# A change to a kernel

A Trainium2 kernel in raw Bass. Each change is traced through the code before it is run; then its result is given, and at the end why.

## The inputs

From the reference program:

~~~python
kernel_name = 'mk_seq_postln_d1_jaxref_r8_1ee1c7'
~~~

The reference program's inputs, by name, type and shape:

~~~text
L0_attn_x: float32 [16, 256, 128]
L0_attn_Wq: float32 [128, 128]
L0_attn_Wk: float32 [128, 128]
L0_attn_Wv: float32 [128, 128]
L0_attn_Wo: float32 [128, 128]
L0_attn_bo: float32 [128]
L0_ffn_ln1_g: float32 [128]
L0_ffn_ln1_b: float32 [128]
L0_ffn_ln2_g: float32 [128]
L0_ffn_ln2_b: float32 [128]
L0_ffn_wq: float32 [128, 128]
L0_ffn_bq: float32 [128]
L0_ffn_wk: float32 [128, 128]
L0_ffn_bk: float32 [128]
L0_ffn_wv: float32 [128, 128]
L0_ffn_bv: float32 [128]
L0_ffn_wo: float32 [128, 128]
L0_ffn_bo: float32 [128]
L0_ffn_gate_w: float32 [128, 8]
L0_ffn_gate_b: float32 [8]
L0_ffn_w1: float32 [8, 128, 512]
L0_ffn_b1: float32 [8, 512]
L0_ffn_w2: float32 [8, 512, 128]
L0_ffn_b2: float32 [8, 128]
~~~

## The kernel

This version passes the check below. Parts that the changes do not touch are left out, as marked.

~~~python
from contextlib import ExitStack
import concourse.bass as bass
from concourse import mybir
F32 = mybir.dt.float32
BF16 = mybir.dt.bfloat16
U32 = mybir.dt.uint32
I32 = mybir.dt.int32
ALU = mybir.AluOpType
ACT = mybir.ActivationFunctionType
AX = mybir.AxisListType
P = 128
B, S, D = 16, 256, 128
H, HD = 16, 8
HH = H // 2
BLK = S // P
JOBS = 2 * B
E, F = 8, 512
# ... lines 18 to 27 left out
ROW = 2 * D + 4
TOKEN_AT = 2 * D
REGION = TOK + P
TILES = TOK // P + E - 1
NOWHERE = 1 << 20
def layer_of(job):
    return 0 if job < B else 1
# ... lines 35 to 40 left out
        for par in range(2):
# ... lines 42 to 45 left out
        for par in range(2):
# ... lines 47 to 58 left out
def hold(eng, sem, value):
    eng.wait_ge(sem, value)
    if not isinstance(value, int):
        eng.sem_inc(HOLDS[eng.engine], 1)
def is_job(k):
    return 0 <= k < JOBS
def seq_postln_kernel(nc, x, Wq, Wk, Wv, Wo, bo, ln1_g, ln1_b, ln2_g, ln2_b, wq, bq, wk, bk, wv, bv,
                      wo, bo1, gate_w, gate_b, w1, b1, w2, b2, out):
    with ExitStack() as ctx:
        def sb(name, shape, dt=F32):
            return ctx.enter_context(nc.sbuf_tensor(name, shape, dt))
        def psum(name, shape):
            return ctx.enter_context(nc.psum_tensor(name, shape, F32))
        def sem(name):
            return ctx.enter_context(nc.semaphore(name))
        parts_dram = nc.dram_tensor("parts_dram", [2, 2 * TERMS, HD, H, S], BF16).ap()
        x1_dram = nc.dram_tensor("x1_dram", [B, S, D], F32).ap()
        rows_dram = nc.dram_tensor("rows_dram", [E * REGION + P, ROW], F32).ap()
# ... lines 77 to 80 left out
        below_b = sb("below_b", [P, P], BF16)
        ones_b = sb("ones_b", [P, P], BF16)
# ... lines 83 to 90 left out
        ln2_all = sb("ln2_all", [P, 2, D])
        gate_w_sb = sb("gate_w_sb", [P, E])
        gate_b_all = sb("gate_b_all", [P, E])
        rev = sb("rev", [P, E])
        expert_no = sb("expert_no", [P, E])
        region_at = sb("region_at", [P, E])
# ... lines 97 to 104 left out
        xin = sb("xin", [P, 2, BLK, D])
        xres = sb("xres", [P, 2, BLK, D])
        xhat = sb("xhat", [P, BLK, D])
# ... lines 108 to 113 left out
        negmax = sb("negmax", [P, 2, HH, BLK])
        m_rest = sb("m_rest", [P, HH * BLK])
        m_parts = sb("m_parts", [P, TERMS, HH * BLK], BF16)
        m_rows = sb("m_rows", [TERMS * HH * BLK, 2, P], BF16)
        probs = sb("probs", [P, 2, UNITS[1], 512])
        oT = sb("oT", [P, 2, S])
        rden = sb("rden", [P, 2, BLK, HH])
        o = sb("o", [P, BLK, D])
        ooT = sb("ooT", [P, S])
        xb = sb("xb", [P, BLK, D])
        y = sb("y", [P, BLK, D])
        st_in = sb("st_in", [P, BLK, 6])
        mv_in = sb("mv_in", [P, BLK, 2])
        ve_in = sb("ve_in", [P, BLK])
        rstd_in = sb("rstd_in", [P, BLK])
        st_y = sb("st_y", [P, BLK, 6])
        mv_y = sb("mv_y", [P, BLK, 2])
        ve_y = sb("ve_y", [P, BLK])
        rstd_y = sb("rstd_y", [P, BLK])
        yn = sb("yn", [P, 2, BLK, D])
        yg = sb("yg", [P, BLK, D])
        rows = sb("rows", [P, 2, BLK, ROW])
        token_no = sb("token_no", [P, BLK])
        part_no = sb("part_no", [P, 1])
        hnT = sb("hnT", [P, S])
        logits = sb("logits", [P, BLK, E])
# ... lines 140 to 150 stand in the diff
        pad_u = sb("pad_u", [P, E], U32)
        count_i = sb("count_i", [P, E], I32)
        tiles_f = sb("tiles_f", [P, E])
# ... lines 154 to 165 left out
        tT = sb("tT", [P, 3, D])
# ... lines 167 to 176 left out
        ps_acc = [psum(f"ps_acc{b}", [P, 512]) for b in range(2)]
        ps_mv = psum("ps_mv", [P, 512])
        ps_x = psum("ps_x", [P, 512])
# ... lines 180 to 188 left out
        x1_out = [sem(f"x1_out{p}") for p in range(2)]
        rows_out = [sem(f"rows_out{p}") for p in range(2)]
# ... lines 191 to 207 left out
        x_turned = sem("x_turned")
# ... lines 209 to 228 left out
        y_rstd = sem("y_rstd")
        y_normed = sem("y_normed")
        in_stats = sem("in_stats")
        in_moments = sem("in_moments")
        in_var = sem("in_var")
        in_rstd = sem("in_rstd")
        xhat_ready = sem("xhat_ready")
        y_gained = sem("y_gained")
        rows_ready = sem("rows_ready")
        hn_turned = sem("hn_turned")
        hnT_ready = sem("hnT_ready")
        gated = sem("gated")
        logits_read = sem("logits_read")
        route_step = sem("route_step")
# ... lines 243 to 248 stand in the diff
        t_turned = sem("t_turned")
        tT_ready = sem("tT_ready")
        mid_scored = sem("mid_scored")
# ... lines 252 to 257 left out
        z_moments = sem("z_moments")
        z_var = sem("z_var")
        z_rstd = sem("z_rstd")
# ... lines 261 to 268 stand in the diff
        block = ctx.enter_context(nc.Block())
        @block.sync
        def _(sp):
            def load_input(i, par, n, d):
                k, g, p = n + d, i + (par + d) // 2, (par + d) % 2
                if k >= 2:
                    hold(sp, x_turned, 2 * i + par + d - 1)
                if layer_of(k) == 0:
                    src = x[2 * g + p]
                else:
                    hold(sp, x1_out[p], 16 * (g - B // 2 + 1))
                    src = x1_dram[2 * g + p - B]
                sp.dma_start(xin[:, p], src.rearrange("(b p) f -> p b f", p=P)).then_inc(xin_in[p], 16)
# ... lines 282 to 298 left out
            def load_ops(i, par, n, d, hf):
# ... lines 300 to 306 left out
                heads = slice(hf * HH, (hf + 1) * HH)
# ... lines 308 to 320 left out
            def store_x1(i, par, n):
                g, p = i + (par - 1) // 2, (par - 1) % 2
                hold(sp, y_normed, 2 * i + par)
                sp.dma_start(x1_dram[2 * g + p].rearrange("(b p) f -> p b f", p=P), yn[:, p]).then_inc(x1_out[p], 16)
# ... lines 325 to 330 left out
            for t, v in enumerate((bq, bk)):
                sp.dma_start(bqk[:, t:t + 1], v.unsqueeze(1)).then_inc(consts_in, 16)
            for t, v in enumerate((ln1_g, ln1_b)):
                sp.dma_start(ln1[:, t:t + 1], v.unsqueeze(1)).then_inc(consts_in, 16)
            sp.dma_start(bv_all[:], bv.partition_broadcast(P)).then_inc(consts_in, 16)
            for t, v in enumerate((ln2_g, ln2_b)):
                sp.dma_start(ln2_all[:, t], v.partition_broadcast(P)).then_inc(consts_in, 16)
            sp.dma_start(gate_w_sb[:], gate_w).then_inc(consts_in, 16)
            sp.dma_start(gate_b_all[:], gate_b.partition_broadcast(P)).then_inc(consts_in, 16)
# ... lines 340 to 360 left out
        def _(pe):
            def max_unit(i, par, n, hf, u):
# ... lines 363 to 390 left out
                last.then_inc(max_scored, 1)
            def exp_unit(i, par, n, hf, u):
# ... lines 393 to 412 left out
                last.then_inc(exp_scored, 1)
            def probs_v(i, par, n, d, hf, g):
# ... lines 415 to 429 left out
                for w in range(4):
# ... lines 431 to 437 left out
                    last = nc.tensor.matmul(ps_acc[hf][32 * w:32 * w + 32, q0:S], v_aug[:, p, kb, h, :], rhs,
                                            start=(g == 0), stop=(g == 3), skip_group_check=True)
                if g == 3:
                    last.then_inc(pv_done, 1)
            def turn_max(i, par, n, d, hf):
# ... lines 443 to 448 left out
                nc.tensor.matmul(ps_mv[0:TERMS * HH * BLK, 0:P], m_parts[:].rearrange("p t h -> p (t h)"), ident_b[:],
                                 start=True, stop=True, skip_group_check=True).then_inc(m_turned, 1)
            def score_v(i, par, n):
# ... lines 452 to 456 left out
                for blk in range(BLK):
                    last = nc.tensor.matmul(ps_mv[:, blk * P:(blk + 1) * P], xT[:, p, blk * P:(blk + 1) * P],
                                            w_in[:, layer_of(k), 2], start=True, stop=True, skip_group_check=True)
                last.then_inc(v_scored, 1)
            def turn_x(i, par, n):
# ... lines 462 to 466 left out
                else:
                    pe.wait_ge(xhat_ready, job - B + 1)
# ... lines 469 to 471 left out
                if is_job(n - 2) and layer_of(n - 2) == 1:
                    pe.wait_ge(logits_read, job - 5 - B + 1)
                for blk in range(BLK):
                    last = nc.tensor.transpose(ps_x[:, blk * P:(blk + 1) * P], src[:, blk, :], ident[:])
                last.then_inc(x_turned, 1)
            def score_qk(i, par, n):
                k, p = n + 3, (par + 3) % 2
                pe.wait_ge(xT_ready, 2 * i + par + 4)
                for t in range(2):
                    last = nc.tensor.matmul(ps_x[:, t * S:(t + 1) * S], w_in[:, layer_of(k), t], xT[:, p],
                                            start=(t == 0), stop=(t == 1), skip_group_check=True)
                last.then_inc(qk_scored, 1)
            def turn_o(i, par, n, d, hf):
                job = 2 * i + par + d
                pe.wait_ge(acc_copied, 2 * job + hf + 1)
                for blk in range(BLK):
                    last = nc.tensor.transpose(ps_acc[hf][:, blk * P:(blk + 1) * P], oT[:, hf, blk * P:(blk + 1) * P], ident[:])
                last.then_inc(o_turned, 1)
            def turn_oo(i, par, n):
                pe.wait_ge(o_ready, 2 * (2 * i + par))
                for blk in range(BLK):
                    last = nc.tensor.transpose(ps_acc[1][:, blk * P:(blk + 1) * P], o[:, blk, :], ident[:])
                last.then_inc(oo_turned, 1)
            def project(i, par, n):
                pe.wait_ge(ooT_ready, 2 * i + par)
                for blk in range(BLK):
                    last = nc.tensor.matmul(ps_acc[1][:, blk * P:(blk + 1) * P], ooT[:, blk * P:(blk + 1) * P],
                                            w_out[:, layer_of(n - 1)], start=True, stop=True, skip_group_check=True)
                last.then_inc(projected, 1)
            def turn_hn(i, par, n):
                pe.wait_ge(rows_ready, 2 * i + par - 1 - B)
                if is_job(n + 2):
                    pe.wait_ge(qk_rested, 2 * i + par + 3)
                if n - 3 >= B:
                    pe.wait_ge(slots_ready, 2 * i + par - 2 - B)
                for blk in range(BLK):
                    last = nc.tensor.transpose(ps_x[:, blk * P:(blk + 1) * P], rows[:, par, blk, 0:D], ident[:])
                last.then_inc(hn_turned, 1)
            def gate(i, par, n):
                pe.wait_ge(hnT_ready, 2 * i + par - 1 - B)
                for blk in range(BLK):
                    last = nc.tensor.matmul(ps_x[:, blk * E:(blk + 1) * E], hnT[:, blk * P:(blk + 1) * P], gate_w_sb[:],
                                            start=True, stop=True, skip_group_check=True)
                last.then_inc(gated, 1)
            def rank(i, par, n):
# ... lines 517 to 526 stand in the diff
                units = max(UNITS[layer_of(k)] for k in (n, n + 1) if is_job(k)) if is_job(n) or is_job(n + 1) else 8
                for u in range(units):
                    if is_job(n + 1) and u < UNITS[layer_of(n + 1)]:
# ... lines 530 to 560 left out
                    if u == 5 and hf == 0 and is_job(n - 1):
                        project(i, par, n)
                    if u == 4 and hf == 1 and is_job(n + 3):
# ... lines 564 to 570 stand in the diff
                step(i, par, n, 1)
            run_slots(pe, slot)
            pe.wait_ge(plan_ready, 1)
            pe.wait_ge(experts_in, 16 * 2 * E)
            pe.wait_ge(bias_rows_in, 16 * 2 * TERMS)
            def turn_t(i, t):
# ... lines 577 to 579 left out
                nc.tensor.transpose(ps_x[:, 0:P], trow[:, t % 6, 0:D], ident[:]).then_inc(t_turned, 1)
            def mid_t(i, t, number):
                e = pe.value_load(tile_e_i[0:1, bass.ds(number, 1)], min_val=0, max_val=E - 1)
# ... lines 583 to 586 left out
                nc.tensor.matmul(bank[:], ones_b[0:TERMS, :], b1_parts[:, bass.ds(e * F, F)], start=True, stop=False,
                                 skip_group_check=True)
                nc.tensor.matmul(bank[:], tT[:, t % 3], w1_sb[:, bass.ds(e * F, F)], start=False, stop=True,
                                 skip_group_check=True).then_inc(mid_scored, 1)
            def turn_mid(i, t):
# ... lines 592 to 595 left out
                for c in range(FC):
                    last = nc.tensor.transpose(bank[:, c * P:(c + 1) * P], mid[:, t % 3, c * P:(c + 1) * P], ident[:])
                last.then_inc(mid_turned, 1)
            def y_t(i, t, number):
# ... lines 600 to 603 left out
                nc.tensor.matmul(ps_mv[:, 0:D], ones_b[0:TERMS, :], b2_parts[:, bass.ds(e * D, D)], start=True, stop=False,
                                 skip_group_check=True)
                for c in range(FC):
                    last = nc.tensor.matmul(ps_mv[:, 0:D], midT[:, t % 3, c * P:(c + 1) * P],
                                            w2_sb[:, bass.ds(e * F + c * D, D)], start=False, stop=(c == FC - 1),
                                            skip_group_check=True)
                last.then_inc(y_scored, 1)
# ... lines 611 to 622 left out
        def _(act):
# ... lines 624 to 638 left out
            def copy_xT(i, par, n):
                k, p = n + 3, (par + 3) % 2
                job = 2 * i + par + 3
                act.wait_ge(x_turned, job + 1)
                if k >= 2:
                    act.wait_ge(v_scored, job - 1)
                if layer_of(k) == 0:
                    ins = nc.scalar.activation(xT[:, p], ps_x[:, 0:S], ACT.Copy)
                else:
                    ins = nc.scalar.activation(xT[:, p], ps_x[:, 0:S], ACT.Identity, bias=ln1[:, 1:2], scale=ln1[:, 0:1])
                ins.then_inc(xT_ready, 1)
            def first_qk(i, par, n):
# ... lines 651 to 660 left out
                ins.then_inc(qk_first, 1)
# ... lines 662 to 665 left out
            def copy_acc(i, par, n, d, hf):
# ... lines 667 to 671 left out
                nc.scalar.activation(oT[:, hf], ps_acc[hf][:, 0:S], ACT.Copy).then_inc(acc_copied, 1)
            def copy_ooT(i, par, n):
# ... lines 674 to 676 left out
                nc.scalar.activation(ooT[:], ps_acc[1][:, 0:S], ACT.Copy).then_inc(ooT_ready, 1)
            def copy_hnT(i, par, n):
                act.wait_ge(hn_turned, 2 * i + par - 1 - B)
                if n - 3 >= B:
                    act.wait_ge(gated, 2 * i + par - 2 - B)
                nc.scalar.activation(hnT[:], ps_x[:, 0:S], ACT.Copy).then_inc(hnT_ready, 1)
# ... lines 683 to 716 left out
            def copy_tT(i, t):
# ... lines 718 to 720 left out
                nc.scalar.activation(tT[:, t % 3], ps_x[:, 0:P], ACT.Copy).then_inc(tT_ready, 1)
# ... lines 722 to 734 left out
        def _(dve):
            def reduce_unit(i, par, n, hf, u):
# ... lines 737 to 743 left out
                if l == 1 or u < 4:
                    blk = u // 4 if l == 1 else 1
                    h = 2 * (u % 4)
                    dst, src = negmax[:, hf, h:h + 2, blk], ps_max[u % 2][:].rearrange("p (a s) -> p a s", a=2)
                else:
                    h = 4 * (u - 4)
                    dst, src = negmax[:, hf, h:h + 4, 0], ps_max[u % 2][:].rearrange("p (a s) -> p a s", a=4)
                nc.vector.tensor_reduce(dst, src, AX.X, ALU.max, negate=True).then_inc(max_reduced, 1)
            def rest_qk(i, par, n):
                k, p = n + 3, (par + 3) % 2
                job = 2 * i + par + 3
                dve.wait_ge(qk_first, job + 1)
                if k >= 1:
                    dve.wait_ge(qk_split, job)
                if layer_of(k) == 0:
                    ins = nc.vector.tensor_tensor(rest[:], ps_x[:].rearrange("p (t s) -> p t s", t=2), parts[:, p, 0:6:5],
                                                  ALU.subtract)
                else:
                    for t in range(2):
                        ins = nc.vector.scalar_tensor_tensor(out=rest[:, t], in0=ps_x[:, t * S:(t + 1) * S],
                                                             scalar=bqk[:, t:t + 1], in1=parts[:, p, 5 * t],
                                                             op0=ALU.add, op1=ALU.subtract)
                ins.then_inc(qk_rested, 1)
            def copy_v(i, par, n):
                k, p = n + 1, (par + 1) % 2
                job = 2 * i + par + 1
                dve.wait_ge(v_scored, job + 1)
                if k >= 2:
                    dve.wait_ge(pv_done, 2 * (job - 1))
                for blk in range(BLK):
                    src = ps_mv[:, blk * P:(blk + 1) * P].rearrange("p (w a d) -> p w a d", w=HH, a=2)
                    for a in range(2):
                        dst = v_aug[:, p, blk, a:H:2, 16 * a:16 * a + HD]
                        if layer_of(k) == 0:
                            ins = nc.vector.tensor_copy(dst, src[:, :, a])
                        else:
                            ins = nc.vector.tensor_tensor(dst, src[:, :, a],
# ... lines 781 to 792 stand in the diff
                nc.vector.tensor_tensor(o[:, :, hf * HH * HD:(hf + 1) * HH * HD].rearrange("p b (h c) -> p b h c", h=HH),
                                        heads[:, :, :, 0:HD],
                                        rden[:, hf].unsqueeze(3).to_broadcast([P, BLK, HH, HD]),
                                        ALU.mult).then_inc(o_ready, 1)
            def add_residual(i, par, n):
                job = 2 * i + par - 1
# ... lines 799 to 806 stand in the diff
            def y_statistics(i, par, n):
                job = 2 * i + par - 1
                dve.wait_ge(y_ready, job + 1)
                if n >= 2:
                    dve.wait_ge(y_moments, job)
# ... lines 812 to 832 stand in the diff
                ins.then_inc(y_normed, 1)
            def input_statistics(i, par, n):
                k, p = n + 3, (par + 3) % 2
                job = 2 * i + par + 3 - B
                dve.wait_ge(xin_in[p], 16 * (i + (par + 3) // 2 + 1))
                if k > B:
                    dve.wait_ge(in_moments, job)
# ... lines 840 to 903 stand in the diff
            nc.vector.memset(v_aug[:], 0.0).then_inc(zeros_ready, 1)
            dve.wait_ge(zeros_ready, 1)
            for a in range(2):
                ins = nc.vector.memset(v_aug[:, :, :, a:H:2, 16 * a + HD:16 * a + HD + 1].rearrange("p j b h c -> p (j b) h c"), 1.0)
            ins.then_inc(zeros_ready, 1)
            dve.wait_ge(biases_in, 32)
            step_no = 0
            for src, dst in ((b1_in, b1_bf), (b2_in, b2_bf)):
                for t in range(TERMS):
                    nc.vector.tensor_copy(dst[:, t], src[:, t]).then_inc(bias_split, 1)
                    step_no += 1
                    dve.wait_ge(bias_split, step_no)
                    if t < TERMS - 1:
                        nc.vector.tensor_tensor(src[:, t + 1], src[:, t], dst[:, t], ALU.subtract).then_inc(bias_split, 1)
# ... lines 918 to 947 stand in the diff
            dve.wait_ge(consts_in, 16 * N_CONSTS)
            run_slots(dve, slot)
            plan = [0]
            def chained(ins):
                ins.then_inc(plan_step, 1)
                plan[0] += 1
# ... lines 954 to 962 stand in the diff
            chained(nc.vector.tensor_copy(ends[:, 0], count_i[:]))
            for t, by in enumerate((1, 2, 4)):
                nc.vector.tensor_copy(ends[:, t + 1, 0:by], ends[:, t, 0:by])
                chained(nc.vector.tensor_tensor(ends[:, t + 1, by:E], ends[:, t, by:E], ends[:, t, 0:E - by], ALU.add))
            chained(nc.vector.tensor_tensor(starts[:], ends[:, 3], ends[:, 0], ALU.subtract))
            ends_b = ends[:, 3].unsqueeze(1).to_broadcast(per_tile)
            starts_b = starts[:].unsqueeze(1).to_broadcast(per_tile)
            nc.vector.tensor_tensor(past[:], tile_no[:], ends_b, ALU.is_ge)
            chained(nc.vector.tensor_tensor(mine[:], tile_no[:], starts_b, ALU.is_ge))
            nc.vector.tensor_tensor(row_terms[:], tile_no[:], starts_b, ALU.subtract)
            chained(nc.vector.tensor_tensor(mine[:], mine[:], past[:], ALU.subtract))
            chained(nc.vector.tensor_scalar(row_terms[:], row_terms[:], float(P), None, ALU.mult))
            chained(nc.vector.tensor_tensor(row_terms[:], row_terms[:], region_at[:].unsqueeze(1).to_broadcast(per_tile), ALU.add))
            nc.vector.tensor_copy(over[:], past[:, :, E - 1])
            chained(nc.vector.tensor_tensor(row_terms[:], row_terms[:], mine[:], ALU.mult))
            nc.vector.tensor_reduce(tile_row[:], row_terms[:], AX.X, ALU.add)
            chained(nc.vector.tensor_tensor(mine[:], mine[:], expert_no[:].unsqueeze(1).to_broadcast(per_tile), ALU.mult))
# ... lines 980 to 990 left out
            def add_t(i, t):
# ... lines 992 to 995 left out
                nc.vector.tensor_tensor(z[:, r], ps_mv[:, 0:D], trow[:, t % 6, D:2 * D], ALU.add).then_inc(z_ready, 1)
# ... lines 997 to 1000 left out
            def out_t(i, t):
# ... lines 1002 to 1005 left out
                nc.vector.tensor_scalar(zout[:, r], z[:, r], zmv[:, r, 0:1], zrstd[:, r:r + 1],
                                        ALU.subtract, ALU.mult).then_inc(z_out, 1)
# ... lines 1008 to 1016 left out
        def _(pool):
# ... lines 1018 to 1028 left out
            def split_max(i, par, n, d, hf):
# ... lines 1030 to 1039 left out
                nc.gpsimd.tensor_tensor(m_rest[:], src, m_parts[:, 0], ALU.subtract).then_inc(m_step, 1)
# ... lines 1041 to 1043 left out
                nc.gpsimd.tensor_tensor(m_parts[:, 2], m_rest[:], m_parts[:, 1], ALU.subtract).then_inc(m_split, 1)
            def third_qk(i, par, n):
                p = (par + 2) % 2
                hold(pool, qk_second, 2 * i + par + 3)
                nc.gpsimd.tensor_tensor(parts[:, p, 2:4], rest[:], parts[:, p, 1:5:3], ALU.subtract).then_inc(qk_split, 1)
            def add_bias(i, par, n):
                hold(pool, xres_in[par], 16 * (i + 1))
                if n >= 1:
                    hold(pool, y_ready, 2 * i + par)
                nc.gpsimd.tensor_tensor(xb[:], xres[:, par], bo_all[:, layer_of(n)].unsqueeze(1).to_broadcast([P, BLK, D]),
                                        ALU.add).then_inc(xb_ready, 1)
# ... lines 1055 to 1069 stand in the diff
                hold(pool, y_ready, job + B + 1)
                if n - 3 >= B:
# ... lines 1072 to 1090 stand in the diff
                n_const[0] += 1
                hold(pool, consts_ready, n_const[0])
            made(nc.gpsimd.memset(ones_b[:], 1.0))
            made(nc.gpsimd.affine_select(out=ident_b[:], in_=ones_b[:], compare_op=ALU.is_equal, fill=0.0, base=0,
                                         pattern=[[1, P]], channel_multiplier=-1))
            made(nc.gpsimd.tensor_copy(ident[:], ident_b[:]))
            made(nc.gpsimd.affine_select(out=below_b[:], in_=ones_b[:], compare_op=ALU.is_gt, fill=0.0, base=0,
                                         pattern=[[1, P]], channel_multiplier=-1))
            made(nc.gpsimd.tensor_scalar(causal_b[:], below_b[:], MASKED, None, ALU.mult))
            made(nc.gpsimd.memset(zero_rows[:], 0.0))
            made(nc.gpsimd.memset(minus_half[:], -0.5))
# ... lines 1102 to 1108 stand in the diff
            made(nc.gpsimd.memset(pad_rows[:], 0.0))
            made(nc.gpsimd.iota(pad_rows[:, TOKEN_AT:TOKEN_AT + 1].bitcast(I32), [[0, 1]], base=NOWHERE, channel_multiplier=0))
            assert n_const[0] == CONST_STEPS
            nc.gpsimd.dma_start(b1_in[:, 0], b1.rearrange("e (c f) -> (e c) f", f=P)).then_inc(biases_in, 16)
            nc.gpsimd.dma_start(b2_in[:, 0], b2).then_inc(biases_in, 16)
            nc.gpsimd.dma_start(rows_dram[E * REGION:E * REGION + P], pad_rows[:]).then_inc(tail_out, 16)
            zero_fill = nc.gpsimd.to_reg(0.0)
            for r in range(2):
                nc.gpsimd.memset(rows[:, r, :, TOKEN_AT:ROW], 0.0)
            hold(pool, consts_in, 16 * N_CONSTS)
            def step(i, par, n, hf):
                for u in range(8):
# ... lines 1121 to 1123 left out
                        if hf == 1 and is_job(n + 1):
                            split_max(i, par, n, 1, 0)
                    if u == 1 and hf == 0 and is_job(n + 2):
# ... lines 1127 to 1141 stand in the diff
                    hold(pool, bias_split, 10)
                    for t in range(TERMS):
                        nc.gpsimd.dma_start(b1_parts[t:t + 1, :], b1_bf[:, t]).then_inc(bias_rows_in, 16)
                        nc.gpsimd.dma_start(b2_parts[t:t + 1, :], b2_bf[:, t]).then_inc(bias_rows_in, 16)
# ... lines 1146 to 1151 stand in the diff
                nc.gpsimd.indirect_dma_start(
                    out=rows_dram, out_offset=bass.IndirectOffsetOnAxis(ap=pad_u[:, e:e + 1], axis=0),
                    in_=pad_rows[:], in_offset=None).then_inc(pads_out, 16)
            def deviation_t(i, t):
                r = t % 3
                hold(pool, z_moments, 6 * i + t + 1)
                nc.gpsimd.tensor_scalar(zve[:, r:r + 1], zmv[:, r, 1:2], EPS, None, ALU.add).then_inc(z_var, 1)
                hold(pool, z_var, 6 * i + t + 1)
                nc.gpsimd.tensor_tensor(zrstd[:, r:r + 1], zve[:, r:r + 1], minus_half[:, 0:1], ALU.pow).then_inc(z_rstd, 1)
            def scatter_t(i, t):
                r = t % 3
                hold(pool, z_out, 6 * i + t + 1)
                nc.gpsimd.indirect_dma_start(
                    out=out_rows, out_offset=bass.IndirectOffsetOnAxis(ap=trow[:, t % 6, TOKEN_AT:TOKEN_AT + 1].bitcast(U32), axis=0),
                    in_=zout[:, r], in_offset=None, bounds_check=TOK - 1, oob_is_err=False).then_inc(out_out[r], 16)
# ... lines 1167 to 1173 left out
        def _(sp):
# ... lines 1175 to 1179 left out
            def load_t(i, t):
# ... lines 1181 to 1183 left out
                sp.dma_start(trow[:, t % 6], rows_dram[bass.ds(at_row, P)]).then_inc(trow_in[t % 6], 16)
# ... lines 1185 to 1211 left out
~~~

## The check

Each version is built for the chip and then run in the instruction-level simulator with its race detector on. The run must end, and the outputs must be finite and agree with the reference within bounds. A version can fail by a data race, a semaphore race, a deadlock, NaN or inf, wrong values, a read of memory that it has not written, or a refusal by the build. The simulator fills memory that was never written with NaN and refuses most reads of bytes that still belong to an earlier tile. The race detector takes semaphore waits and drains, with what follows from them, as order. Queue order serves between TensorE's matmuls and transposes, except in the row-tile case below; on another engine it does not order a compute instruction's write after an earlier compute instruction's read, whatever the distance. It also counts as data races, when nothing orders them, two engines on one PSUM bank and 32-partition quadrant, reads included; two matmuls from different row tiles of one tiling mode into one bank and quadrant; and two Pool instructions in which different Q7 cores both read or both write the same 16 partitions, the cores being counted from each operand's start partition. A wait on an engine's compute instruction covers its earlier compute instructions. Most reads of SBUF or PSUM bytes last written under another tensor's name are refused, padding included.

## Change 1, to the kernel above

~~~diff
--- before.py
+++ after.py
@@ -140,11 +140,9 @@
         top = sb("top", [P, BLK])
         is_top = sb("is_top", [P, BLK, E])
         first = sb("first", [P, BLK])
-        onehot = sb("onehot", [P, BLK, E])
         onehot_b = sb("onehot_b", [P, BLK, E], BF16)
-        base = sb("base", [P, 3, E])
+        base = sb("base", [P, E])
         at = sb("at", [P, BLK, E])
-        slot_f = sb("slot_f", [P, BLK])
         slot_u = sb("slot_u", [P, 2, BLK], U32)
         pad_rows = sb("pad_rows", [P, ROW])
         pad_at = sb("pad_at", [P, E])
@@ -243,6 +241,7 @@
         onehot_ready = sem("onehot_ready")
         ranked = sem("ranked")
         rank_step = sem("rank_step")
+        base_moved = sem("base_moved")
         slots_ready = sem("slots_ready")
         plan_step = sem("plan_step")
         plan_ready = sem("plan_ready")
@@ -261,8 +260,8 @@
         z_out = sem("z_out")
         for e in (nc.vector, nc.gpsimd, nc.sync):
             HOLDS[e.engine] = sem(f"holds{len(HOLDS) % 3}")
-        ROUTE_STEPS = 4
-        RANK_STEPS = 5
+        ROUTE_STEPS = 3
+        RANK_STEPS = 2
         N_CONSTS = 8 + 2 + 2 + 3 + 2 + 2
         CONST_STEPS = 16
         PLAN_STEPS = 17
@@ -517,10 +516,13 @@
                 pe.wait_ge(onehot_ready, 2 * i + par - 1 - B)
                 if is_job(n + 3):
                     pe.wait_ge(qk_rested, 2 * i + par + 4)
-                rhs = onehot_b[:].rearrange("p b e -> p (b e)")
-                nc.tensor.matmul(ps_x[:, 0:BLK * E], below_b[:], rhs, start=True, stop=True, skip_group_check=True)
-                nc.tensor.matmul(ps_x[:, BLK * E:2 * BLK * E], ones_b[:], rhs, start=True, stop=True,
-                                 skip_group_check=True).then_inc(ranked, 1)
+                nc.tensor.matmul(ps_x[:, 0:BLK * E], below_b[:], onehot_b[:].rearrange("p b e -> p (b e)"),
+                                 start=True, stop=False, skip_group_check=True)
+                nc.tensor.matmul(ps_x[:, E:BLK * E], ones_b[:], onehot_b[:, 0], start=False, stop=True, skip_group_check=True)
+                for blk in range(BLK):
+                    last = nc.tensor.matmul(ps_x[:, BLK * E:(BLK + 1) * E], ones_b[:], onehot_b[:, blk],
+                                            start=(blk == 0), stop=(blk == BLK - 1), skip_group_check=True)
+                last.then_inc(ranked, 1)
             pe.wait_ge(consts_in, 16 * N_CONSTS)
             pe.wait_ge(consts_ready, CONST_STEPS)
             def step(i, par, n, hf):
@@ -564,7 +566,7 @@
                         score_qk(i, par, n)
                     if u == 6 and hf == 0 and is_job(n - 2) and layer_of(n - 2) == 1:
                         gate(i, par, n)
-                    if u == 7 and hf == 1 and is_job(n - 2) and layer_of(n - 2) == 1:
+                    if u == 5 and hf == 1 and is_job(n - 2) and layer_of(n - 2) == 1:
                         rank(i, par, n)
             def slot(i, par, n):
                 step(i, par, n, 0)
@@ -781,12 +783,15 @@
                                                           bv_all[:].rearrange("p (w a d) -> p w a d", w=HH, a=2)[:, :, a],
                                                           ALU.add)
                 ins.then_inc(v_ready, 1)
-            def normalise_o(i, par, n, d, hf):
-                k = n + d
+            def invert_denominators(i, par, n, d, hf):
                 job = 2 * i + par + d
                 dve.wait_ge(o_turned, 2 * job + hf + 1)
                 heads = ps_acc[hf][:, 0:S].rearrange("p (b h c) -> p b h c", b=BLK, h=HH)
                 nc.vector.reciprocal(rden[:, hf], heads[:, :, :, HD]).then_inc(den_inverted, 1)
+            def scale_o(i, par, n, d, hf):
+                k = n + d
+                job = 2 * i + par + d
+                heads = ps_acc[hf][:, 0:S].rearrange("p (b h c) -> p b h c", b=BLK, h=HH)
                 dve.wait_ge(den_inverted, 2 * job + hf + 1)
                 if hf == 0 and k >= 1:
                     dve.wait_ge(oo_turned, job)
@@ -799,8 +804,9 @@
                 dve.wait_ge(projected, job + 1)
                 dve.wait_ge(xb_ready, job + 1)
                 if n >= 2:
-                    dve.wait_ge(y_normed, job)
-                    if layer_of(n - 2) == 1:
+                    if layer_of(n - 2) == 0:
+                        dve.wait_ge(y_normed, job)
+                    else:
                         dve.wait_ge(y_gained, job - B)
                 nc.vector.tensor_tensor(y[:], ps_acc[1][:, 0:S].rearrange("p (b f) -> p b f", b=BLK), xb[:],
                                         ALU.add).then_inc(y_ready, 1)
@@ -812,21 +818,17 @@
                 for blk in range(BLK):
                     ins = nc.vector.bn_stats(st_y[:, blk], y[:, blk])
                 ins.then_inc(y_stats, 1)
-                if n >= 2:
-                    dve.wait_ge(y_normed, job)
+            def y_mean_var(i, par, n):
+                job = 2 * i + par - 1
                 hold(dve, y_stats, job + 1)
                 for blk in range(BLK):
                     ins = nc.vector.bn_aggr(mv_y[:, blk], st_y[:, blk])
                 ins.then_inc(y_moments, 1)
             def normalise_y(i, par, n):
                 g, p = i + (par - 1) // 2, (par - 1) % 2
-                job = 2 * i + par - 1
-                dve.wait_ge(y_rstd, job + 1)
+                dve.wait_ge(y_rstd, 2 * i + par)
                 if n >= 3:
-                    if layer_of(n - 3) == 0:
-                        dve.wait_ge(x1_out[p], 16 * g)
-                    else:
-                        dve.wait_ge(y_gained, job - 1 - B)
+                    dve.wait_ge(x1_out[p], 16 * g)
                 for blk in range(BLK):
                     ins = nc.vector.tensor_scalar(yn[:, p, blk], y[:, blk], mv_y[:, blk, 0:1], rstd_y[:, blk:blk + 1],
                                                   ALU.subtract, ALU.mult)
@@ -840,64 +842,60 @@
                 for blk in range(BLK):
                     ins = nc.vector.bn_stats(st_in[:, blk], xin[:, p, blk])
                 ins.then_inc(in_stats, 1)
+            def input_mean_var(i, par, n):
+                k = n + 3
+                job = 2 * i + par + 3 - B
                 if k > B:
                     dve.wait_ge(xhat_ready, job)
                 hold(dve, in_stats, job + 1)
                 for blk in range(BLK):
                     ins = nc.vector.bn_aggr(mv_in[:, blk], st_in[:, blk])
                 ins.then_inc(in_moments, 1)
-            def normalise_input(i, par, n):
-                k, p = n + 3, (par + 3) % 2
-                job = 2 * i + par + 3
-                dve.wait_ge(in_rstd, job - B + 1)
-                if k > B:
-                    dve.wait_ge(x_turned, job)
-                for blk in range(BLK):
-                    ins = nc.vector.tensor_scalar(xhat[:, blk], xin[:, p, blk], mv_in[:, blk, 0:1], rstd_in[:, blk:blk + 1],
-                                                  ALU.subtract, ALU.mult)
-                ins.then_inc(xhat_ready, 1)
-            def route(i, par, n):
+            def route(i, par, n, step):
                 job = 2 * i + par - 2 - B
-                steps = ROUTE_STEPS * job
-                dve.wait_ge(gated, job + 1)
-                nc.vector.tensor_tensor(logits[:], ps_x[:, 0:BLK * E].rearrange("p (b e) -> p b e", b=BLK),
-                                        gate_b_all[:].unsqueeze(1).to_broadcast([P, BLK, E]), ALU.add).then_inc(logits_read, 1)
-                dve.wait_ge(logits_read, job + 1)
-                nc.vector.tensor_reduce(top[:], logits[:], AX.X, ALU.max).then_inc(route_step, 1)
-                dve.wait_ge(route_step, steps + 1)
-                nc.vector.tensor_tensor(is_top[:], logits[:], top[:].unsqueeze(2).to_broadcast([P, BLK, E]),
-                                        ALU.is_equal).then_inc(route_step, 1)
-                dve.wait_ge(route_step, steps + 2)
-                nc.vector.tensor_tensor(is_top[:], is_top[:], rev[:].unsqueeze(1).to_broadcast([P, BLK, E]),
-                                        ALU.mult).then_inc(route_step, 1)
-                dve.wait_ge(route_step, steps + 3)
-                nc.vector.tensor_reduce(first[:], is_top[:], AX.X, ALU.max).then_inc(route_step, 1)
-                dve.wait_ge(route_step, steps + 4)
-                for dst in (onehot, onehot_b):
-                    ins = nc.vector.tensor_tensor(dst[:], rev[:].unsqueeze(1).to_broadcast([P, BLK, E]),
-                                                  first[:].unsqueeze(2).to_broadcast([P, BLK, E]), ALU.is_equal)
-                ins.then_inc(onehot_ready, 1)
-            def place(i, par, n):
+                if step == 0:
+                    dve.wait_ge(gated, job + 1)
+                    if n - 3 >= B:
+                        dve.wait_ge(route_step, ROUTE_STEPS * job)
+                    nc.vector.tensor_tensor(logits[:], ps_x[:, 0:BLK * E].rearrange("p (b e) -> p b e", b=BLK),
+                                            gate_b_all[:].unsqueeze(1).to_broadcast([P, BLK, E]), ALU.add).then_inc(logits_read, 1)
+                    return
+                if step == 1:
+                    dve.wait_ge(logits_read, job + 1)
+                    ins = nc.vector.tensor_reduce(top[:], logits[:], AX.X, ALU.max)
+                else:
+                    dve.wait_ge(route_step, ROUTE_STEPS * job + step - 1)
+                if step == 2:
+                    for blk in range(BLK):
+                        ins = nc.vector.scalar_tensor_tensor(out=is_top[:, blk], in0=logits[:, blk], scalar=top[:, blk:blk + 1],
+                                                             in1=rev[:], op0=ALU.is_equal, op1=ALU.mult)
+                if step == 3:
+                    ins = nc.vector.tensor_reduce(first[:], is_top[:], AX.X, ALU.max)
+                if step < 4:
+                    ins.then_inc(route_step, 1)
+                else:
+                    if n - 3 >= B:
+                        dve.wait_ge(rank_step, RANK_STEPS * job)
+                    nc.vector.tensor_tensor(onehot_b[:], rev[:].unsqueeze(1).to_broadcast([P, BLK, E]),
+                                            first[:].unsqueeze(2).to_broadcast([P, BLK, E]), ALU.is_equal).then_inc(onehot_ready, 1)
+            def place(i, par, n, step):
                 job = 2 * i + par - 2 - B
-                steps = RANK_STEPS * job
-                ranks = ps_x[:, 0:BLK * E].rearrange("p (b e) -> p b e", b=BLK)
-                counts = ps_x[:, BLK * E:2 * BLK * E].rearrange("p (b e) -> p b e", b=BLK)
-                dve.wait_ge(ranked, job + 1)
-                nc.vector.tensor_tensor(base[:, 1], base[:, 0], counts[:, 0], ALU.add).then_inc(rank_step, 1)
-                dve.wait_ge(rank_step, steps + 1)
-                nc.vector.tensor_tensor(base[:, 2], base[:, 1], counts[:, 1], ALU.add)
-                nc.vector.tensor_tensor(at[:], ranks, base[:, 0:2], ALU.add).then_inc(rank_step, 1)
-                dve.wait_ge(rank_step, steps + 2)
-                nc.vector.tensor_copy(base[:, 0], base[:, 2])
-                nc.vector.tensor_tensor(at[:], at[:], onehot[:], ALU.mult).then_inc(rank_step, 1)
-                dve.wait_ge(rank_step, steps + 3)
-                nc.vector.tensor_reduce(slot_f[:], at[:], AX.X, ALU.add).then_inc(rank_step, 1)
-                dve.wait_ge(rank_step, steps + 4)
-                if n - 4 >= B:
-                    dve.wait_ge(rows_out[par], 32 * (i - B // 2 - 1))
-                nc.vector.tensor_copy(slot_u[:, par], slot_f[:]).then_inc(rank_step, 1)
-                dve.wait_ge(rank_step, steps + 5)
-                nc.vector.tensor_copy(at[:, 0, 0:2], slot_f[:]).then_inc(slots_ready, 1)
+                if step == 0:
+                    dve.wait_ge(ranked, job + 1)
+                    if n - 3 >= B:
+                        dve.wait_ge(base_moved, job)
+                    nc.vector.tensor_tensor(at[:], ps_x[:, 0:BLK * E].rearrange("p (b e) -> p b e", b=BLK),
+                                            base[:].unsqueeze(1).to_broadcast([P, BLK, E]), ALU.add).then_inc(rank_step, 1)
+                    nc.vector.tensor_tensor(base[:], base[:], ps_x[:, BLK * E:(BLK + 1) * E], ALU.add).then_inc(base_moved, 1)
+                if step == 1:
+                    dve.wait_ge(rank_step, RANK_STEPS * job + 1)
+                    nc.vector.tensor_tensor(at[:], at[:], onehot_b[:], ALU.mult).then_inc(rank_step, 1)
+                if step == 2:
+                    dve.wait_ge(rank_step, RANK_STEPS * job + 2)
+                    if n - 4 >= B:
+                        dve.wait_ge(rows_out[par], 32 * (i - B // 2 - 1))
+                    with nc.allow_low_precision(reason="whole numbers, one of them not zero"):
+                        nc.vector.tensor_reduce(slot_u[:, par], at[:], AX.X, ALU.add).then_inc(slots_ready, 1)
             for r in range(4):
                 for t, pair_of_bf16 in enumerate((0, 0x3F803F80)):
                     nc.vector.memset(qk_ops[:, r, t].rearrange("p h s -> p (h s)").bitcast(U32), pair_of_bf16)
@@ -918,30 +916,44 @@
                         step_no += 1
                         dve.wait_ge(bias_split, step_no)
             def step(i, par, n, hf):
+                routed = is_job(n - 2) and layer_of(n - 2) == 1
                 for u in range(8):
+                    if u in (6, 7) and hf == 1 and routed:
+                        place(i, par, n, u - 6)
                     if is_job(n + 1) and u < UNITS[layer_of(n + 1)]:
                         reduce_unit(i, par, n, hf, u)
-                    if u == 0 and hf == 1 and is_job(n - 1):
-                        add_residual(i, par, n)
-                        y_statistics(i, par, n)
-                    if u == 0 and hf == 1 and is_job(n + 3) and layer_of(n + 3) == 1:
-                        normalise_input(i, par, n)
-                    if u == 2 and hf == 0 and is_job(n - 1):
-                        normalise_o(i, par, n, -1, 1)
-                    if u == 3 and hf == 0 and is_job(n + 1):
-                        copy_v(i, par, n)
-                    if u == 3 and hf == 1 and is_job(n):
-                        normalise_o(i, par, n, 0, 0)
-                    if u == 5 and hf == 1 and is_job(n - 1):
-                        normalise_y(i, par, n)
-                    if u == 5 and hf == 0 and is_job(n + 3) and layer_of(n + 3) == 1:
-                        input_statistics(i, par, n)
-                    if u == 4 and hf == 1 and is_job(n + 3):
-                        rest_qk(i, par, n)
-                    if u == 7 and hf == 0 and is_job(n - 2) and layer_of(n - 2) == 1:
-                        route(i, par, n)
-                    if u == 7 and hf == 1 and is_job(n - 2) and layer_of(n - 2) == 1:
-                        place(i, par, n)
+                    if hf == 0:
+                        if u == 2 and is_job(n - 1):
+                            invert_denominators(i, par, n, -1, 1)
+                        if u == 3 and is_job(n - 1):
+                            scale_o(i, par, n, -1, 1)
+                        if u == 3 and is_job(n + 1):
+                            copy_v(i, par, n)
+                        if u == 4 and is_job(n + 3) and layer_of(n + 3) == 1:
+                            input_statistics(i, par, n)
+                        if u == 5 and is_job(n + 3) and layer_of(n + 3) == 1:
+                            input_mean_var(i, par, n)
+                        if u == 7 and routed:
+                            route(i, par, n, 0)
+                    else:
+                        if u == 0 and is_job(n - 1):
+                            add_residual(i, par, n)
+                        if u == 1 and is_job(n - 1):
+                            y_statistics(i, par, n)
+                        if u == 2 and is_job(n - 1):
+                            y_mean_var(i, par, n)
+                        if u == 3 and is_job(n):
+                            invert_denominators(i, par, n, 0, 0)
+                        if u == 4 and is_job(n + 3):
+                            rest_qk(i, par, n)
+                        if u == 4 and is_job(n):
+                            scale_o(i, par, n, 0, 0)
+                        if u == 5 and is_job(n - 1) and layer_of(n - 1) == 0:
+                            normalise_y(i, par, n)
+                        if u < 4 and routed:
+                            route(i, par, n, u + 1)
+                        if u == 7 and routed:
+                            place(i, par, n, 2)
             def slot(i, par, n):
                 step(i, par, n, 0)
                 step(i, par, n, 1)
@@ -954,9 +966,9 @@
                 dve.wait_ge(plan_step, plan[0])
             dve.wait_ge(slots_ready, B)
             per_tile = [P, TILES, E]
-            chained(nc.vector.tensor_scalar(pad_at[:], base[:, 0], part_no[:], None, ALU.add))
+            chained(nc.vector.tensor_scalar(pad_at[:], base[:], part_no[:], None, ALU.add))
             chained(nc.vector.tensor_copy(pad_u[:], pad_at[:]))
-            chained(nc.vector.tensor_tensor(tiles_f[:], base[:, 0], region_at[:], ALU.subtract))
+            chained(nc.vector.tensor_tensor(tiles_f[:], base[:], region_at[:], ALU.subtract))
             chained(nc.vector.tensor_scalar(tiles_f[:], tiles_f[:], float(P - 1), None, ALU.add))
             chained(nc.vector.tensor_copy(count_i[:], tiles_f[:]))
             chained(nc.vector.tensor_scalar(count_i[:], count_i[:], 7, None, ALU.arith_shift_right))
@@ -1055,15 +1067,25 @@
             def y_deviation(i, par, n):
                 job = 2 * i + par - 1
                 hold(pool, y_moments, job + 1)
+                if n - 2 >= B:
+                    hold(pool, rows_ready, job - B)
                 nc.gpsimd.tensor_scalar(ve_y[:], mv_y[:, :, 1], EPS, None, ALU.add).then_inc(y_var, 1)
                 hold(pool, y_var, job + 1)
                 nc.gpsimd.tensor_tensor(rstd_y[:], ve_y[:], minus_half[:], ALU.pow).then_inc(y_rstd, 1)
-            def input_deviation(i, par, n):
+            def normalise_input(i, par, n):
                 job = 2 * i + par + 3 - B
                 hold(pool, in_moments, job + 1)
                 nc.gpsimd.tensor_scalar(ve_in[:], mv_in[:, :, 1], EPS, None, ALU.add).then_inc(in_var, 1)
                 hold(pool, in_var, job + 1)
                 nc.gpsimd.tensor_tensor(rstd_in[:], ve_in[:], minus_half[:], ALU.pow).then_inc(in_rstd, 1)
+                hold(pool, in_rstd, job + 1)
+                if n + 3 > B:
+                    hold(pool, x_turned, job + B)
+                p = (par + 3) % 2
+                for blk in range(BLK):
+                    ins = nc.gpsimd.tensor_scalar(xhat[:, blk], xin[:, p, blk], mv_in[:, blk, 0:1], rstd_in[:, blk:blk + 1],
+                                                  ALU.subtract, ALU.mult)
+                ins.then_inc(xhat_ready, 1)
             def make_rows(i, par, n):
                 g, p = i + (par - 1) // 2, (par - 1) % 2
                 job = 2 * i + par - 1 - B
@@ -1072,19 +1094,24 @@
                     hold(pool, rows_out[p], 32 * (g - B // 2))
                 nc.gpsimd.tensor_tensor(rows[:, p, :, D:2 * D], y[:], xres[:, p], ALU.add)
                 nc.gpsimd.tensor_copy(rows[:, p, :, TOKEN_AT].bitcast(I32), token_no[:])
-                hold(pool, y_normed, job + B + 1)
-                nc.gpsimd.tensor_tensor(yg[:], yn[:, p], ln2_all[:, 0].unsqueeze(1).to_broadcast([P, BLK, D]),
-                                        ALU.mult).then_inc(y_gained, 1)
+                for blk in range(BLK):
+                    ins = nc.gpsimd.scalar_tensor_tensor(out=yg[:, blk], in0=y[:, blk], scalar=mv_y[:, blk, 0:1],
+                                                         in1=ln2_all[:, 0], op0=ALU.subtract, op1=ALU.mult)
+                ins.then_inc(y_gained, 1)
                 hold(pool, y_gained, job + 1)
                 nc.gpsimd.tensor_scalar(token_no[:], token_no[:], float(S), None, ALU.add)
-                nc.gpsimd.tensor_tensor(rows[:, p, :, 0:D], yg[:], ln2_all[:, 1].unsqueeze(1).to_broadcast([P, BLK, D]),
-                                        ALU.add).then_inc(rows_ready, 1)
+                hold(pool, y_rstd, job + B + 1)
+                for blk in range(BLK):
+                    ins = nc.gpsimd.scalar_tensor_tensor(out=rows[:, p, blk, 0:D], in0=yg[:, blk], scalar=rstd_y[:, blk:blk + 1],
+                                                         in1=ln2_all[:, 1], op0=ALU.mult, op1=ALU.add)
+                ins.then_inc(rows_ready, 1)
             def scatter_rows(i, par, n):
-                hold(pool, slots_ready, 2 * i + par - 1 - B)
+                p = (par - 3) % 2
+                hold(pool, slots_ready, 2 * i + par - 2 - B)
                 for blk in range(BLK):
                     nc.gpsimd.indirect_dma_start(
-                        out=rows_dram, out_offset=bass.IndirectOffsetOnAxis(ap=slot_u[:, par, blk:blk + 1], axis=0),
-                        in_=rows[:, par, blk, :], in_offset=None).then_inc(rows_out[par], 16)
+                        out=rows_dram, out_offset=bass.IndirectOffsetOnAxis(ap=slot_u[:, p, blk:blk + 1], axis=0),
+                        in_=rows[:, p, blk, :], in_offset=None).then_inc(rows_out[p], 16)
             n_const = [0]
             def made(ins):
                 ins.then_inc(consts_ready, 1)
@@ -1102,7 +1129,7 @@
             made(nc.gpsimd.iota(rev[:], [[-1, E]], base=E, channel_multiplier=0, allow_small_or_imprecise_dtypes=True))
             made(nc.gpsimd.iota(expert_no[:], [[1, E]], base=0, channel_multiplier=0, allow_small_or_imprecise_dtypes=True))
             made(nc.gpsimd.iota(region_at[:], [[REGION, E]], base=0, channel_multiplier=0, allow_small_or_imprecise_dtypes=True))
-            made(nc.gpsimd.tensor_copy(base[:, 0], region_at[:]))
+            made(nc.gpsimd.tensor_copy(base[:], region_at[:]))
             made(nc.gpsimd.iota(token_no[:], [[P, BLK]], base=0, channel_multiplier=1, allow_small_or_imprecise_dtypes=True))
             made(nc.gpsimd.tensor_copy(part_no[:], token_no[:, 0:1]))
             made(nc.gpsimd.iota(tile_no[:], [[1, TILES], [0, E]], base=0, channel_multiplier=0, allow_small_or_imprecise_dtypes=True))
@@ -1127,15 +1154,15 @@
                         third_qk(i, par, n)
                     if is_job(n) and layer_of(n) == 0 and u < UNITS[0]:
                         mask_unit(i, par, n, hf, u)
-                    if u == 0 and hf == 1 and is_job(n - 1):
+                    if u == 2 and hf == 1 and is_job(n - 1):
                         y_deviation(i, par, n)
-                    if u == 2 and hf == 1 and is_job(n):
+                    if u == 3 and hf == 1 and is_job(n):
                         add_bias(i, par, n)
                     if u == 4 and hf == 1 and is_job(n - 1) and layer_of(n - 1) == 1:
                         make_rows(i, par, n)
-                    if u == 5 and hf == 0 and is_job(n + 3) and layer_of(n + 3) == 1:
-                        input_deviation(i, par, n)
-                    if u == 7 and hf == 1 and is_job(n - 2) and layer_of(n - 2) == 1:
+                    if u == 6 and hf == 0 and is_job(n + 3) and layer_of(n + 3) == 1:
+                        normalise_input(i, par, n)
+                    if u == 2 and hf == 0 and is_job(n - 3) and layer_of(n - 3) == 1:
                         scatter_rows(i, par, n)
             def slot(i, par, n):
                 if n == -2:
@@ -1146,6 +1173,7 @@
                 step(i, par, n, 0)
                 step(i, par, n, 1)
             run_slots(pool, slot)
+            scatter_rows((JOBS + 2) // 2, 0, JOBS + 2)
             hold(pool, plan_ready, 1)
             hold(pool, tail_out, 16)
             for e in range(E):
~~~

### Trace

1. Hunks in order.
- SBUF: `onehot` and `slot_f` go; `base` shrinks from [P, 3, E] to [P, E].
- Semaphores: `base_moved` is added; `ROUTE_STEPS` 4 to 3, `RANK_STEPS` 5 to 2.
- PE `rank`: five matmuls over ps_x columns 0:24, moved from u 7 to u 5.
- DVE `normalise_o` is split in two; `add_residual`, `y_statistics` and `normalise_y` change waits; `y_mean_var` is separate.
- `input_mean_var` is split off; `normalise_input` moves to Pool.
- DVE `route` and `place` are cut into steps; `onehot_b` serves the product; `slot_u` is reduced directly.
- DVE schedule and plan operands change.
- Pool: `y_deviation`, `make_rows`, `scatter_rows` and the schedule change; one trailing scatter is added.

2. PE `rank` values. `below_b` with `start=True` writes columns 0:16. `ones_b` times block 0 with `start=False` reaches columns 8:16, whose bits are set, so block 0's counts add to block 1's ranks. Then `start=True` on columns 16:24 clears the bank's bits. The Trainium skill's PSUM page says such a start clears bits and not data, and columns 0:16 are already complete. Block 1 then adds to 16:24, where the bits are set. Ranks and total counts come out as needed.

3. Could `rank` overwrite live columns of ps_x? PE issues it at u 5, hf 1, after `score_qk` at u 4, with `pe.wait_ge(qk_rested, 2 * i + par + 4)` when job n+3 exists. DVE's `rest_qk` stands at u 4, before `place` at u 6. The onehot comes from `route(..., 4)` at u 3. Neither needs the other's later instruction, so no cycle appears here. The next slot's `turn_hn` waits on `slots_ready` n-2-B, which covers every `place` read of job n-3.

4. Router counters. For routed job 0: `top`, `is_top` and `first` raise `route_step` to 1, 2, 3. Steps 2, 3, 4 wait for 1, 2, 3. Job 1 waits for 3 before writing `logits`, then 4, 5, 6. Job 15 waits for 45, then ends at 48. `rank_step` goes 1, 2 for job 0; job 1 waits for 2 before `onehot_b`, then for 3 and 4; job 15 ends at 32. The constants agree. The wait for `RANK_STEPS * job` closes the previous product's read of `onehot_b`; the previous `ranked` wait on DVE closes PE's read.

5. `at` across jobs: its last reader is the `slot_u` reduction, which increments `slots_ready`. Does a later write wait for it? The next `turn_hn` waits on `slots_ready`, then `hn_turned`, `hnT_ready`, `gated`, and DVE's `dve.wait_ge(gated, job + 1)` in route step 0. That chain precedes the next `place`. It closes.

6. `base` inside one `place` step 0. The two DVE instructions are adjacent:
`nc.vector.tensor_tensor(at[:], ..., base[:].unsqueeze(1).to_broadcast([P, BLK, E]), ALU.add).then_inc(rank_step, 1)`
`nc.vector.tensor_tensor(base[:], base[:], ps_x[:, BLK * E:(BLK + 1) * E], ALU.add).then_inc(base_moved, 1)`
The first reads all 32 bytes of `base` per partition, twice through the broadcast. The second writes the same 32 bytes. Is there a wait between them? The wait on `ranked` precedes both. `dve.wait_ge(base_moved, job)` is guarded by `n - 3 >= B`, also precedes both, and asks only for the previous job's increment. The first wait on this job's `rank_step` value 2*job+1 is in step 1, after the base write has been issued.

7. Test whether queue order can serve. The check says that on an engine other than TensorE it does not order a write after an earlier read, at any distance. No drain is present, and both instructions have the same inputs ready. For job 0 (slot n=18): wait `ranked` at 1, read `base`, write `base`. A middle job 7 has `ranked` at 8 and `base_moved` at 7, met before the pair. Job 15 has 16 and 15. In all sixteen the read and the write have no order. The removed code wrote `base[:, 0]` only after `dve.wait_ge(rank_step, steps + 2)`, and that value covered the `at` sum which read it. The DVE pipeline flush described by the Trainium skill's Vector page is not an explicit drain or a wait.

8. The y path: `add_residual` drops `y_normed` when job n-2 is layer 1 and waits for `y_gained`. The Pool copy to `rows`' second half reads y earlier on that engine, and all `yg` blocks read y by that count. `mv_y` has its last reader there too; a layer 0 job keeps `y_normed`. `rstd_y` is rewritten after `rows_ready` job-B for layer 1, and after the `y_normed` to `y_moments` chain for layer 0. `yg` is covered by the same `rows_ready` hold. These close.

9. Pool `normalise_input`: `in_moments` of the new job follows `xhat_ready` of the previous one, so `mv_in` and `rstd_in` are free; `x_turned` at job+B frees `xhat`. Its operands are all SBUF, legal for GpSimd. `xin` is released by `x_turned`, which follows `xhat_ready`.

10. `token_no` is copied and then incremented in `make_rows`, but `hold(pool, y_gained, job + 1)` lies between, and that wait covers the earlier copy. It closes, unlike the pair in step 6.

11. Delayed scatter: slot n uses p of n-3 and waits `slots_ready` n-2-B, which counts job n-3. The final call with i=17, n=34 uses p=1, job 31, and waits for 16. The `slot_u` reuse wait `32 * (i - B // 2 - 1)` asks for both DMAs of each earlier same-parity job. The reduction writes U32 inside `allow_low_precision`, and only one entry per row is nonzero. `pad_at` takes `base` after `slots_ready` B, which covers the last base write.

12. Ranking: the unordered read and write of `base` occur in every routed job on every schedule. No cycle was traced in the printed changes, and the arithmetic agrees. The race detector should therefore object first, at the first `place` step 0. The forecast is a data race.

Verdict before the run: it fails with a data race (chance of passing: 4 in 100).

### Result

The version was refused by the build.

~~~text
ValueError: I-10357: Engine Pool is invalid for TensorScalarPtr instruction. Must be DVE. A scalar_tensor_tensor runs only on the Vector engine (DVE), and the compiler refuses the program. Use nc.vector.scalar_tensor_tensor
  line 44, in run_slots: slot(n // 2, n % 2, n)
  line 1174, in slot: step(i, par, n, 1)
  line 1162, in step: make_rows(i, par, n)
  line 1098, in make_rows: ins = nc.gpsimd.scalar_tensor_tensor(out=yg[:, blk], in0=y[:, blk], scalar=mv_y[:, blk, 0:1],
~~~

## Trying a fix

Line 1098 is the `yg` call in `make_rows`: the build refuses `scalar_tensor_tensor` on Pool. The change introduced that call and a second one for `rows`, which would be refused next. Kept on Pool, the repair must form `(y - mean) * rstd * gain + bias` from operations Pool accepts. Pool `tensor_scalar` with two pointer operands was already built in `normalise_input`; the gain and bias fit `tensor_tensor`. Three dependent stages need two completion waits, so `y_scaled` is added and the `y_rstd` hold moves forward. `y_gained` stays on the last read of `y`, `mv_y` and `rstd_y`, where `add_residual` needs it. The refusal also hid the pair in step 6: `base` is read, then rewritten unordered. A wait for `rank_step` at `RANK_STEPS * job + 1` between them supplies that order.

~~~diff
--- before.py
+++ after.py
@@ -233,4 +233,5 @@
         xhat_ready = sem("xhat_ready")
         y_gained = sem("y_gained")
+        y_scaled = sem("y_scaled")
         rows_ready = sem("rows_ready")
         hn_turned = sem("hn_turned")
@@ -887,4 +888,5 @@
                     nc.vector.tensor_tensor(at[:], ps_x[:, 0:BLK * E].rearrange("p (b e) -> p b e", b=BLK),
                                             base[:].unsqueeze(1).to_broadcast([P, BLK, E]), ALU.add).then_inc(rank_step, 1)
+                    dve.wait_ge(rank_step, RANK_STEPS * job + 1)
                     nc.vector.tensor_tensor(base[:], base[:], ps_x[:, BLK * E:(BLK + 1) * E], ALU.add).then_inc(base_moved, 1)
                 if step == 1:
@@ -1095,15 +1097,16 @@
                 nc.gpsimd.tensor_tensor(rows[:, p, :, D:2 * D], y[:], xres[:, p], ALU.add)
                 nc.gpsimd.tensor_copy(rows[:, p, :, TOKEN_AT].bitcast(I32), token_no[:])
-                for blk in range(BLK):
-                    ins = nc.gpsimd.scalar_tensor_tensor(out=yg[:, blk], in0=y[:, blk], scalar=mv_y[:, blk, 0:1],
-                                                         in1=ln2_all[:, 0], op0=ALU.subtract, op1=ALU.mult)
+                hold(pool, y_rstd, job + B + 1)
+                for blk in range(BLK):
+                    ins = nc.gpsimd.tensor_scalar(yg[:, blk], y[:, blk], mv_y[:, blk, 0:1], rstd_y[:, blk:blk + 1],
+                                                  ALU.subtract, ALU.mult)
                 ins.then_inc(y_gained, 1)
                 hold(pool, y_gained, job + 1)
                 nc.gpsimd.tensor_scalar(token_no[:], token_no[:], float(S), None, ALU.add)
-                hold(pool, y_rstd, job + B + 1)
-                for blk in range(BLK):
-                    ins = nc.gpsimd.scalar_tensor_tensor(out=rows[:, p, blk, 0:D], in0=yg[:, blk], scalar=rstd_y[:, blk:blk + 1],
-                                                         in1=ln2_all[:, 1], op0=ALU.mult, op1=ALU.add)
-                ins.then_inc(rows_ready, 1)
+                nc.gpsimd.tensor_tensor(yg[:], yg[:], ln2_all[:, 0].unsqueeze(1).to_broadcast([P, BLK, D]),
+                                        ALU.mult).then_inc(y_scaled, 1)
+                hold(pool, y_scaled, job + 1)
+                nc.gpsimd.tensor_tensor(rows[:, p, :, 0:D], yg[:], ln2_all[:, 1].unsqueeze(1).to_broadcast([P, BLK, D]),
+                                        ALU.add).then_inc(rows_ready, 1)
             def scatter_rows(i, par, n):
                 p = (par - 3) % 2
~~~

Pool then uses only instruction forms it already used, and each stage of `yg` waits for the one before it. The `rows_ready` hold still frees `yg` for the next job. The `base` wait counts the immediately preceding `at` sum, so it cannot close a cycle. One semaphore is added and no SBUF space. The remaining risk is a fault in the rescheduled parts that the refusal hid, especially behind lines not printed. Chance of passing: 77 in 100.

The patched version passed the check.

The run confirms that the build accepts the three Pool stages and that the check passes; the patched version was not run on a chip. It cures the refusal for the check. It gives up multiplying by the gain before `y_rstd` arrives, a part of the change. Both mends were run together, so neither the need for the `base` wait nor its effect was tested alone. No further printed place shows either slip.

## Why change 1 failed

The message gives the deciding rule: a `scalar_tensor_tensor` runs only on the Vector engine. While the Pool program is generated, `make_rows` is first reached at n = 17, because its guard needs `layer_of(n - 1) == 1`. Before the change Pool used `tensor_tensor` for gain and bias, and the printed `scalar_tensor_tensor` in `rest_qk` stood on `nc.vector`.

On a chip. The build refuses this version, so no program exists and nothing reaches a chip.

The trace in hindsight. Step 8 missed the fault. It followed "all `yg` blocks read y by that count" through the semaphores and never asked whether Pool may issue the instruction. Step 9 checked Pool operands only for `normalise_input`, whose `tensor_scalar` was accepted. The diff prints `nc.gpsimd.scalar_tensor_tensor` twice where Pool `tensor_tensor` lines were removed. That new pairing of engine and instruction called for a check.

Step 12 let the race detector object first, although a refusal by the build comes before any simulation. Step 8 also calls the addition of `y` and `xres` a copy, which does no harm. Step 1 counts five matmuls in `rank`, but with `BLK` = 2 there are four: one with `below_b` and three with `ones_b`. This does no harm either.

The pair in steps 6 and 7 breaks the check's stated rule: no wait stands between the read of `base` for `at` and the write of `base`. No run showed that race, since the refused version was never simulated and the patched version has the wait, so it is likely rather than shown.

To carry over. When a change puts an instruction, fused or not, on another engine, check that this engine may issue that very instruction before tracing its semaphores. Rank a refusal by the build above any race.
